# A change to a kernel

A Trainium2 kernel in raw Bass. Each change is traced through the code before it is run; then its result is given, and at the end why.

## The inputs

From the reference program:

~~~python
kernel_name = 'mk_metaformer_d2_conv_nchw96_d6ddd1'
~~~

The reference program's inputs, by name, type and shape:

~~~text
x: float32 [32, 96, 56, 56]
L0_conv_w_exp: float32 [576, 96]
L0_conv_g1: float32 [576]
L0_conv_b1: float32 [576]
L0_conv_m1: float32 [576]
L0_conv_v1: float32 [576]
L0_conv_w_dw: float32 [576, 1, 3, 3]
L0_conv_g2: float32 [576]
L0_conv_b2: float32 [576]
L0_conv_m2: float32 [576]
L0_conv_v2: float32 [576]
L0_conv_w_se1: float32 [24, 576]
L0_conv_b_se1: float32 [24]
L0_conv_w_se2: float32 [576, 24]
L0_conv_b_se2: float32 [576]
L0_conv_w_proj: float32 [96, 576]
L0_conv_g3: float32 [96]
L0_conv_b3: float32 [96]
L0_conv_m3: float32 [96]
L0_conv_v3: float32 [96]
L0_ffn_W1: float32 [384, 96]
L0_ffn_b1: float32 [384]
L0_ffn_W2: float32 [96, 384]
L0_ffn_b2: float32 [96]
L1_conv_w1: float32 [96, 96]
L1_conv_b1: float32 [96]
L1_conv_w21: float32 [96, 96]
L1_conv_b21: float32 [96]
L1_conv_w22: float32 [96, 96]
L1_conv_b22: float32 [96]
L1_conv_w3: float32 [96, 96]
L1_conv_b3: float32 [96]
L1_conv_gn1_w: float32 [96]
L1_conv_gn1_b: float32 [96]
L1_conv_gn2_w: float32 [96]
L1_conv_gn2_b: float32 [96]
L1_ffn_W1: float32 [384, 96]
L1_ffn_b1: float32 [384]
L1_ffn_W2: float32 [96, 384]
L1_ffn_b2: float32 [96]
~~~

## The kernel

This version passes the check below. Parts that the changes do not touch are left out, as marked.

~~~python
import concourse.bass as bass
from concourse import mybir
fp32, fp16, fp8, i32 = mybir.dt.float32, mybir.dt.float16, mybir.dt.float8e5, mybir.dt.int32
ALU = mybir.AluOpType
ACT = mybir.ActivationFunctionType
NIMG, C, HH, WW = 32, 96, 56, 56
NPOS = HH * WW
ROWS = 7
NT = HH // ROWS
TW = ROWS * WW
MID, SEH = 576, 24
NCH = MID // 128
CW = MID - NCH * 128
NCK = NCH + 1
NDV = NCH - 1
AHEAD = 2
PH = 4
UNITS, SLOTS = 3, 4
NGR = (MID - NDV * 128) // 32
PW = WW + 2
TAPS = 9
HALF = HH // 2
NTH = HALF // ROWS
QH = HALF // PH
EROWS = QH + 1
XROWS = PH * (2 * QH + 1)
HID, NHC = 4 * C, 4 * C // 128
GP = WW + 1
GLEN = (HH + 2) * GP + 2
SW = ROWS * GP
VR, VW = 32, NPOS // 32
VT = VR // NT
QUAD = 32
SEEDS, ITERS = 3, 3
NEWT = 3 * ITERS
RSQRT_SEED = float(0x5F3759DF - ITERS * (1 << 23) - (1 << 31))
EPS_BN, EPS_LNC, EPS_LNT, EPS_GN = 1e-3, 1e-6, 1e-5, 1e-5
EPS_B = (EPS_LNT, EPS_LNC, EPS_LNT)
RING = 3
NQ = C // 32
PERIOD = 10000
TIMES = {
    "SP": {
        "load_x": (1832,), "rstd_a": (4902,), "fetch_a": (4931, 5374, 5857, 5900, 6400, 6627, 6900, 6929),
        "save_s": (5677, 6677, 6723, 6855, 7082, 7091, 7815, 8098), "texp 0": (8799, 9304, 10303, 10366),
        "texp 1": (11310, 11671, 11721, 12321), "texp 2": (13348, 13418, 13488, 13551),
        "fetch_s": (17458, 17933, 18453, 18458, 18703, 18742, 19029, 19049), "rstd 0": (20616,),
        "fetch 0": (20784, 20831, 20837, 20843, 21157, 21301, 21302, 21694), "rstd 1": (22328,),
        "fetch 1": (23260, 23290, 23343, 23381, 23422, 23460, 23664, 24595),
        "shift": (24665, 24876, 24982, 25058, 25721, 25722, 26264, 26463), "rstd 2": (28520,),
        "fetch 2": (28558, 28645, 28683, 28721, 29544, 30077, 30293, 30355),
        "store": (30260, 30746, 30809, 30936, 31085, 31161, 31687, 31821)},
    "PE": {
        "center_a": (2930, 3375, 3666, 3845, 3961, 3995, 3996, 4332),
        "var_a": (3849, 3859, 3904, 4073, 4097, 4335, 4336, 4364),
        "expand 0": (4853, 5512, 6134, 6250, 6252, 6330, 6871, 7379), "texp 0": (6825, 7264, 9741, 9748),
        "expand 1": (9717, 9794, 10020, 10610, 10846, 11218, 11556, 11586),
        "tconv 0": (10144, 10175, 10366, 10439), "texp 1": (10623, 10774, 10855, 11064),
        "tconv 1": (11286, 12720, 12732, 12931),
        "expand 2": (11680, 11776, 11786, 11908, 12142, 12300, 12700, 13244),
        "texp 2": (12910, 12979, 13135, 13185), "tconv 2": (13285, 13293, 13549, 13565), "se1": (16104,),
        "se2": (16249,), "proj": (16959, 17245, 18111, 18371, 18743, 19027, 19118, 19481),
        "center 0": (17920, 18618, 18664, 18783, 19245, 19269, 19345, 19725),
        "var 0": (18224, 18950, 19026, 19276, 19320, 19439, 19788, 20048),
        "up 0": (20590, 20691, 20820, 20999, 21106, 21313, 21736, 21751),
        "down 0": (20895, 21070, 21285, 21468, 21775, 21812, 21914, 22130),
        "center 1": (21198, 21342, 21717, 21788, 21901, 22051, 22192, 22285),
        "var 1": (21301, 21882, 21898, 21969, 22002, 22247, 22316, 22492),
        "conv1": (23128, 23220, 23267, 23280, 23352, 23553, 23686, 23799), "gn 0": (23891,),
        "combo": (24379, 24390, 24475, 24764, 25147, 25452, 25664, 26125),
        "fold": (24412, 24606, 25058, 25389, 25481, 26025, 26580, 26807), "gn 1": (26897,), "gn_weights": (27054,),
        "conv3": (27269, 27378, 27421, 27431, 27445, 27554, 27627, 27656),
        "center 2": (27342, 27444, 27451, 27595, 27692, 27896, 27902, 28087),
        "var 2": (27561, 27593, 27629, 27662, 27904, 27977, 28134, 28192),
        "up 1": (28932, 29089, 29395, 29645, 29904, 29955, 30150, 30276),
        "down 1": (29306, 29371, 29844, 30061, 30210, 30287, 30534, 30893)},
    "ACT": {
        "center_a": (3485, 3805, 3930, 4351, 4378, 4548, 4596, 4650),
        "expand 0": (6378, 6780, 6997, 7100, 7119, 7160, 7222, 7725), "texp 0": (7251, 7299, 9535, 9633),
        "silu2 0": (9468, 11523), "expand 1": (9508, 9893, 9929, 10551, 10751, 11101, 11648, 11677),
        "tconv 0": (10085, 10155, 10238, 10511), "texp 1": (10563, 10604, 10929, 10941),
        "tconv 1": (11611, 12565, 12823, 13054),
        "expand 2": (11794, 11926, 12012, 12099, 12492, 12547, 12613, 13259),
        "texp 2": (12890, 12957, 13020, 13053), "tconv 2": (13317, 13414, 13522, 13740), "silu2 1": (13568, 15111),
        "silu2 2": (15691, 16435), "se1": (16781,), "se3": (17081,),
        "center 0": (18314, 18522, 18606, 18654, 18957, 19185, 19453, 19722),
        "up 0": (20539, 20595, 20669, 20760, 21031, 21664, 21674, 21954),
        "quant 0": (20620, 20725, 20935, 21087, 21665, 21874, 22049, 22110),
        "down 0": (20780, 20974, 21142, 21612, 21871, 21986, 22243, 22370),
        "center 1": (21062, 21527, 21699, 22036, 22103, 22330, 22481, 22487),
        "conv1": (23102, 23136, 23231, 23444, 23504, 23673, 23742, 23780), "gelu1": (24516, 24920, 24926, 24944),
        "combo": (25176, 25335, 25376, 25414, 25883, 26039, 26540, 26805),
        "fold": (25278, 25839, 25946, 26117, 26395, 26634, 27208, 27210),
        "center 2": (27415, 27791, 27840, 28151, 28221, 28266, 28312, 28313),
        "up 1": (28783, 28817, 29461, 29488, 29721, 29760, 29974, 30095),
        "quant 1": (28883, 29012, 29470, 29636, 29854, 30087, 30187, 30414),
        "down 1": (29201, 29327, 29696, 29841, 30089, 30260, 30503, 30688)},
    "DVE": {
        "rstd_a": (4562,), "norm_a": (4688, 5183, 5364, 5669, 5951, 6083, 6315, 6746),
        "dw 0 0": (7077, 7355, 7798, 7838, 8090, 8167, 8442, 8730, 9009),
        "dw 0 1": (9411, 9665, 9728, 9762, 10489, 10889, 11068, 11263, 11389),
        "dw 1 0": (11390, 11529, 11692, 11791, 11927, 12015, 12234, 12474, 12573),
        "dw 1 1": (12592, 12739, 12740, 12771, 12786, 12994, 13087, 13121, 13604),
        "dw 2 0": (13684, 13954, 14444, 14454, 14463, 14662, 14672, 14681, 14689),
        "dw 2 1": (14841, 14914, 14949, 15049, 15131, 15208, 15227, 15507, 15613), "se2": (16447,),
        "se3": (16491,), "x1": (17306, 17733, 18175, 18354, 18720, 18735, 19002, 19329), "rstd 0": (19808,),
        "norm 0": (20453, 20716, 20806, 20891, 20919, 21149, 21471, 21642),
        "quant 0": (20896, 20897, 21085, 21378, 21533, 21766, 21879, 22067),
        "add 0": (21271, 21379, 21500, 21592, 21878, 21940, 22330, 22364), "rstd 1": (22484,),
        "norm 1": (22762, 22770, 22800, 22914, 23023, 23172, 23762, 23773),
        "stats": (23021, 23252, 23434, 23633, 24011, 24040, 24050, 24211), "gn 0": (24236,),
        "sum": (25868, 26122, 26191, 26273, 26318, 26492, 26551, 26599), "gn 1": (26707,), "gn_weights": (27007,),
        "x2": (27258, 27377, 27481, 27586, 27684, 27745, 27801, 27916), "rstd 2": (28296,),
        "norm 2": (28378, 28562, 28718, 28794, 29241, 29352, 29799, 29815),
        "quant 1": (28495, 28955, 29252, 29541, 29770, 30051, 30060, 30369),
        "add 1": (29194, 29242, 30058, 30155, 30192, 30802, 30858, 31244)},
    "POOL": {
        "norm_a": (12718, 12775, 12862, 12887, 12912, 13053, 16342, 17167), "gn 0": (27816,)},
}
LEAD = {
    1: ("load_x", "center_a", "var_a", "rstd_a", "fetch_a", "norm_a", "save_s", "expand 0", "expand 1", "dw 0 0", "dw 0 1"),
    0: ("expand 2", "dw 1 0", "dw 1 1", "dw 2 0", "dw 2 1", "silu2 0", "silu2 1", "silu2 2", "texp 0", "texp 1",
        "texp 2", "tconv 0", "tconv 1", "tconv 2", "se1", "se2", "se3", "fetch_s", "proj", "x1", "center 0", "var 0",
        "rstd 0"),
    -2: ("fetch 2", "norm 2", "up 1", "quant 1", "down 1", "add 1", "store"),
}
WHOLE = ("load_x", "rstd_a", "rstd", "se1", "se2", "se3", "gn", "gn_weights")
USES_RING = ("center_a", "center", "expand", "texp", "tconv", "se1", "se2", "proj", "down", "fold")
def lead_of(family):
    return next((lead for lead, families in LEAD.items() if family in families), -1)
def timetable():
    plan = {engine: [] for engine in TIMES}
    for engine, families in TIMES.items():
        for family, times in families.items():
            name, *index = family.split()
            for t, time in enumerate(times):
                step = (name, *map(int, index)) if name in WHOLE else (name, *map(int, index), t)
                plan[engine] += [(PERIOD * m + time, m - lead_of(family), step) for m in range(NIMG)]
        plan[engine].sort()
    return plan
def with_banks():
    plan = timetable()
    read_at = {(i, step): time for engine in ("DVE", "ACT") for time, i, step in plan[engine]
               if engine == "ACT" or step[0] in ("x1", "se2")}
    last = {bank: None for bank in range(RING)}
    free = {bank: bank - PERIOD * NIMG for bank in range(RING)}
    sums = {}
    bank_of = {}
    out = {"PE": []}
    for _, i, step in plan["PE"]:
        bank = prev = None
        if step[0] in USES_RING:
            bank = min(free, key=lambda b: free[b])
            prev = last[bank]
            last[bank] = (step, i)
            reader = ("x1", step[1]) if step[0] == "proj" else step
            bank_of[i, reader] = bank
            free[bank] = read_at[i, reader]
        elif step[0] in ("var", "var_a") and step[-1] == 0:
# ... lines 160 to 166 left out
def program(nc, x, w, out, s_dram, var_dram):
    sb = nc.alloc_sbuf_tensor
    XFULL = [sb(f"x{n}", [128, NPOS], fp32) for n in range(2)]
    X = [buf[0:C, :] for buf in XFULL]
    XCA = sb("xc_a", [128, XROWS * WW], fp32)
    Hm = [sb(f"mid{n}", [128, PW * PW], fp32) for n in range(2)]
    ACC0 = [sb(f"conv0_{n}", [128, HALF * WW], fp32) for n in range(3)]
    ACC = [None] + [sb(f"conv{k}", [128, NPOS], fp32) for k in range(1, NCH)]
    ACC4 = sb("conv4", [128, HALF * WW], fp32)
    EB = sb("phases", [128, SLOTS, EROWS * PW], fp32)
    FB = sb("phases_on", [128, SLOTS, QH * PW], fp32)
    SQA = [sb(f"sq_a{n}", [128, TW], fp32) for n in range(2)]
    RA = [sb(f"r_a{n}", [C, TW], fp32) for n in range(2)]
    XN8 = [sb(f"xn8_{n}", [128, TW], fp8) for n in range(2)]
    XC0 = sb("xc_0", [C, NPOS], fp32)
    GFULL = sb("g", [128, GLEN], fp32)
    G = GFULL[0:C, :]
    XCB = G[:, 0:NPOS]
    SH = [sb(f"shifted{n}", [128, 4, SW], fp32) for n in range(2)]
    n16, n8 = NHC * TW, NHC * TW // 2
    HB = sb("hidden", [128, n16 + n8], fp32)
# ... lines 188 to 192 left out
    T = [buf[:, 0:NQ * TW].rearrange("p (m n) -> p m n", m=NQ) for buf in (T0, HB)]
    Y2 = [sb(f"ffn_out{n}", [C, TW], fp16) for n in range(2)]
    SQB = [sb(f"sq_b{n}", [128, TW], fp32) for n in range(2)]
    RB = [sb(f"r_b{n}", [C, TW], fp32) for n in range(2)]
    WEXP = sb("w_exp", [128, MID], fp32)
    BN = sb("bn", [128, 4, NCK], fp32)
    SCB = sb("bn_affine", [128, 2, NCK], fp32)
    WDW = sb("w_dw", [128, NDV, TAPS], fp32)
    WT = sb("w_phase", [128, NGR * 3 * 2], fp32)
    BSE2 = sb("b_se2", [128, NCK], fp32)
    WP = sb("w_proj", [128, NCK + 1, C], fp32)
    WPS = sb("w_proj_gated", [128, NCK + 1, C], fp32)
    SE1 = sb("w_se1", [128, NCK, SEH], fp32)
    SE2 = XFULL[0][C:C + SEH, 0:NCK * 128]
    BSE1 = XFULL[0][C:C + SEH, NCK * 128:NCK * 128 + 1]
    S1 = XFULL[0][C:C + SEH, NCK * 128 + 1:NCK * 128 + 2]
    BN3 = sb("bn3", [C, 4], fp32)
    B3 = sb("bn3_bias", [C, 1], fp32)
    TWZ = sb("w_toeplitz", [128, NGR * 3 * 2, 32], fp32)
    CEN = sb("centering", [128, C], fp32)
    MEAN = sb("mean_w", [C, C], fp32)
    ROW = sb("row_select", [128, NT - 1 + QUAD], fp32)
    WL1 = sb("w_l1", [128, 4, C], fp32)
    VL1 = sb("v_l1", [C, 8], fp32)
    WC = sb("w_combo", [128, 2, C], fp32)
    FOLD = sb("fold", [128, 32], fp32)
    W3S = sb("w3_scaled", [128, C], fp32)
    W1Q = sb("w1_q", [128, 2, HID], fp8)
    W2Q = sb("w2_q", [128, 2, NHC, C], fp8)
    B1Q = sb("b1_q", [128, 2, NHC], fp32)
    B2Q = sb("b2_q", [C, 2], fp32)
    SUMS = sb("pool_sums", [128, 2 * NDV + PH * UNITS], fp32)
    GATE = sb("gate", [128, 3, NCK], fp32)
    V = {th: sb(f"var_{th}", [VT * QUAD, VW], fp32) for th in "ab"}
    Y = {th: sb(f"rstd_{th}", [VT * QUAD, VW], fp32) for th in "ab"}
    TMP = {th: sb(f"newton_{th}", [VT * QUAD, VW], fp32) for th in "ab"}
    ST = sb("bn_stats", [C, NT, 6], fp32)
    GN = sb("gn_small", [C, 12], fp32)
    AG_M, AG_V, MU, DV, EV, GV, GY, GT, GA, GC, GM, B3C = range(12)
    ring = [nc.alloc_psum_tensor(f"bank{n}", [128, 512], fp32) for n in range(RING)]
    small_a, small_b = (nc.alloc_psum_tensor(f"sums_{th}", [128, 512], fp32) for th in "ab")
    PB = nc.alloc_psum_tensor("b_banks", [128, 3, 512], fp32)
    VPS = {"a": small_a[:, 0:VW], "c": small_a[:, 128:128 + VW], "b": small_b[:, 0:VW]}
    GNP = small_b[0:C, 400:404]
    names = """rows_cleared weights_loaded late_loaded constants_ready setup_dve setup_pool
        x_loaded centered_a squared_a varsummed_a seed_a rstd_a rstd_stored_a normed_a xplus_a s_stored
        expanded activated1 convolved activated2 t_expanded t_activated t_copied t_convolved t_activated2
        se_matmul se_scalar se_vector projected layer0_done
        centered_c squared_c varsummed_c seed_c rstd_c rstd_stored_c
        centered_b squared_b varsummed_b seed_b rstd_b rstd_stored_b normed_b
        up_done up_evacuated biased quantised down_done down_evacuated down_biased ffn_added
        conv1_done conv1_evacuated stats_done gn_vector gn_matmul gn_rstd gn_affine g_padded gelu1_done
        combos_done gelus_done folded z_stored w3_scaled conv3_done conv3_added""".split()
    sem = {n: nc.alloc_semaphore(n) for n in names}
    rstd_loaded = {th: [nc.alloc_semaphore(f"rstd_loaded_{th}{n}") for n in range(2)] for th in "ab"}
    s_loaded = [nc.alloc_semaphore(f"s_loaded{n}") for n in range(2)]
    shifted = [nc.alloc_semaphore(f"shifted{n}") for n in range(2)]
    stored = [nc.alloc_semaphore(f"stored{t}") for t in range(NT)]
    N_EXP = NDV * NT
    N_TE, N_TC = UNITS * SLOTS, UNITS * PH
    N_COPY = 2 * SLOTS
    N_DW = NDV * 2 * TAPS
    N_SHIFT = 5
    GN_V, GN_P = 7, 3
    def at(count):
        return max(count, 0)
    def tile(buf, t, p=C):
        return buf[0:p, t * TW:(t + 1) * TW]
    def conv(k, h, parity):
        return ACC[k][:, h * HALF * WW:(h + 1) * HALF * WW] if k else ACC0[2 if h else parity][:, :]
    def xc_tile(t, p=C):
        return XCA[0:p, WW + t * TW:WW + (t + 1) * TW]
    def xc_phase(s, h):
        return XCA[:, :].rearrange("p (q s w) -> p s q w", s=PH, w=WW)[:, s, QH * h:QH * h + EROWS, :]
    def slot_of(u, p):
        return (p, u) if u < 2 else (SLOTS + p % 2, p // 2)
    def phase_rows(buf, p, q, c):
        return buf[:, p, :].rearrange("p (q w) -> p q w", w=PW)[:, 0:q, c:c + WW]
    def conv_rows(u, r):
        half = conv(NDV, u, 0) if u < 2 else ACC4[:, :]
        return half.rearrange("p (q r w) -> p r q w", r=PH, w=WW)[:, r, :, :]
    def mid_rows(n, r, rows, c=1):
        return Hm[n][:, :].rearrange("p (h w) -> p h w", w=PW)[:, r:r + rows, c:c + WW]
    def g_rows(r, rows):
        a = (r + 1) * GP + 1
        return G[:, a:a + rows * GP].rearrange("p (h w) -> p h w", w=GP)[:, :, 0:WW]
    def g_pads():
        return G[:, 2 * GP:2 * GP + HH * GP].rearrange("p (h w) -> p h w", w=GP)[:, :, 0:1]
    def rows(ap):
        return ap.rearrange("p (h w) -> p h w", w=WW)
    def wait_sums(pe, prev):
        if prev is None:
            return
        (name, *a), i = prev
        if name == "var_a":
            pe.wait_ge(sem["seed_a"], at(3 * (i + 1) + 1))
        elif a[0] == 0:
            pe.wait_ge(sem["seed_c"], at(3 * i + 1))
        else:
            pe.wait_ge(sem["seed_b"], at(3 * (2 * (i - 1) + a[0] - 1) + 1))
    def wait_bank(pe, prev):
        if prev is None:
            return
        (name, *a), i = prev
        if name == "center_a":
            pe.wait_ge(sem["squared_a"], at(NT * (i + 1) + a[0] + 1))
        elif name == "center":
            L, t = a
            pe.wait_ge(sem["squared_b" if L else "squared_c"], at(NT * (2 * (i - 1) + L - 1 if L else i) + t + 1))
        elif name == "expand":
            k, t = a
            pe.wait_ge(sem["activated1"], at(N_EXP * (i + (k < AHEAD)) + NT * k + t + 1))
        elif name == "texp":
            pe.wait_ge(sem["t_activated"], at(N_TE * i + SLOTS * a[0] + a[1] + 1))
        elif name == "tconv":
            pe.wait_ge(sem["t_activated2"], at(N_TC * i + PH * a[0] + a[1] + 1))
        elif name == "down":
            pe.wait_ge(sem["down_evacuated"], at(NT * (2 * (i - 1 - a[0]) + a[0]) + a[1] + 1))
        elif name == "fold":
            pe.wait_ge(sem["z_stored"], at(NT * (i - 1) + a[0] + 1))
        elif name == "se1":
            pe.wait_ge(sem["se_scalar"], at(2 * i + 1))
        elif name == "se2":
            pe.wait_ge(sem["se_vector"], at(3 * i + 1))
        elif name == "proj":
            pe.wait_ge(sem["layer0_done"], at(NT * i + a[0] + 1))
    def vector_newton(y, v, tmp, s, base):
        n = 0
        for it in range(ITERS):
            if n:
                nc.vector.wait_ge(sem[s], at(base + n))
            nc.vector.scalar_tensor_tensor(out=tmp, in0=y, scalar=float(4 ** (ITERS - it)), in1=y,
                                           op0=ALU.mult, op1=ALU.mult).then_inc(sem[s], 1)
            nc.vector.wait_ge(sem[s], at(base + n + 1))
            nc.vector.tensor_tensor(tmp, tmp, v, ALU.mult).then_inc(sem[s], 1)
            nc.vector.wait_ge(sem[s], at(base + n + 2))
            nc.vector.scalar_tensor_tensor(out=y, in0=tmp, scalar=-3.0, in1=y,
                                           op0=ALU.add, op1=ALU.mult).then_inc(sem[s], 1)
            n += 3
    def vector_seed(y, v, s, base):
        nc.vector.wait_ge(sem[s], at(base + 1))
        nc.vector.tensor_scalar(y.bitcast(i32), v.bitcast(i32), 1, None, ALU.logical_shift_right)\
            .then_inc(sem[s], 1)
        nc.vector.wait_ge(sem[s], at(base + 2))
        nc.vector.tensor_scalar(y.bitcast(i32), y.bitcast(i32), -1.0, RSQRT_SEED, ALU.mult, ALU.add)\
            .then_inc(sem[s], 1)
    def sync_steps(sp):
        def rstd_out(th, bufs, count):
            sp.wait_ge(sem[f"rstd_{th}"], at(NEWT * count))
            dram = var_dram[th]
            slices = dram.rearrange("(t j c) -> j t c", t=NT, j=VT)
            for j in range(VT):
                sp.dma_start(slices[j, :, :], Y[bufs][QUAD * j:QUAD * j + NT, :])\
                    .then_inc(sem[f"rstd_stored_{th}"], 16)
        def rstd_in(row, t, stored_rows, buf, normed, norm_before):
            if t == 0:
                sp.wait_ge(sem[f"rstd_stored_{row}"], at(16 * VT * stored_rows))
            sp.wait_ge(sem[normed], at(norm_before))
            sp.dma_start(buf[:, :], var_dram[row][t * TW:(t + 1) * TW].partition_broadcast(C))\
                .then_inc(rstd_loaded["a" if row == "a" else "b"][t % 2], 16)
        for i, (name, *arg), _, _ in plan["SP"]:
            a, b, e, n, parity = i, i - 1, i - 2, i + 1, i % 2
            XA, XB = X[parity], X[1 - parity]
            has_next = n < NIMG
            if name == "load_x":
                for t in range(NT):
                    sp.wait_ge(stored[t], at(16 * b))
                if n == 1:
                    sp.wait_ge(sem["constants_ready"], 1)
                sp.dma_start(XA[:, :], x[n, :, :]).then_inc(sem["x_loaded"], 16)
            elif name == "rstd_a":
                sp.wait_ge(sem["normed_a"], at(NT * n))
                rstd_out("a", "a", n + 1)
                sp.wait_ge(sem["layer0_done"], at(NT * a))
            elif name == "fetch_a":
                t = arg[0]
                rstd_in("a", t, n + 1, RA[t % 2], "normed_a", NT * n + t - 1 if t >= 2 else 0)
            elif name == "save_s":
                store_s(sp, n, arg[0], XA)
            elif name == "rstd":
                L = arg[0]
                if L == 0:
                    sp.wait_ge(sem["normed_b"], at(NT * (3 * a - 2)))
                    rstd_out("c", "a", a + 1)
                else:
                    sp.wait_ge(sem["normed_b"], at(NT * (3 * b + 2 * (L - 1))))
                    rstd_out("b", "b", 2 * b + L)
            elif name == "fetch":
                L, t = arg
                m = e if L == 2 else b
                rstd_in("b" if L else "c", t, 2 * m + L if L else m + 1, RB[t % 2], "normed_b",
                        NT * (3 * m + L) + t - 1)
            elif name == "texp":
                u, p = arg
                sp.wait_ge(sem["t_activated"], at(N_TE * a + SLOTS * u + p + 1))
                sp.dma_start(FB[0:64, p, :], EB[64:128, p, 0:QH * PW]).then_inc(sem["t_copied"], 16)
                sp.dma_start(FB[64:128, p, :], EB[0:64, p, PW:EROWS * PW]).then_inc(sem["t_copied"], 16)
            elif name == "shift":
                t = arg[0]
                if t == 0:
                    sp.wait_ge(sem["g_padded"], at(3 * (b + 1)))
                sp.wait_ge(sem["gelu1_done"], at(NT // 2 * b + min((ROWS * t + ROWS) // (2 * ROWS) + 1, NT // 2)))
                sp.wait_ge(sem["combos_done"], at(NQ * (NT * b + t - 1)))
                a0 = (ROWS * t + 1) * GP + 1
                buf = SH[t % 2]
                sp.dma_start(buf[32:64, :, :], G[32:64, a0:a0 + SW].unsqueeze(1).to_broadcast([32, 4, SW]))\
                    .then_inc(shifted[t % 2], 16)
                for g, d in ((0, -1), (2, 1)):
                    sp.dma_start(buf[32 * g:32 * g + 32, 0, :], G[32 * g:32 * g + 32, a0 - d:a0 - d + SW])\
                        .then_inc(shifted[t % 2], 16)
                    src = bass.AP(tensor=GFULL, offset=32 * g * GLEN + a0 - d * GP - d,
                                  ap=[[GLEN, 32], [d, 3], [1, SW]])
                    sp.dma_start(buf[32 * g:32 * g + 32, 1:4, :], src).then_inc(shifted[t % 2], 16)
            elif name == "fetch_s":
                t = arg[0]
                if t == 0:
                    sp.wait_ge(sem["s_stored"], at(16 * NT * (a + 1)))
                    if has_next:
                        sp.wait_ge(sem["normed_a"], at(NT * (n + 1)))
                load_s(sp, a, t)
            elif name == "store":
                t = arg[0]
                sp.wait_ge(sem["ffn_added"], at(2 * NT * e + NT + t + 1))
                sp.dma_start(out[e, :, t * TW:(t + 1) * TW], tile(XA, t)).then_inc(stored[t], 16)
    def store_s(sp, n, t, XA):
        sp.wait_ge(sem["xplus_a"], at(NT * n + t + 1))
        sp.dma_start(s_dram[n, :, t * TW:(t + 1) * TW], tile(XA, t)).then_inc(sem["s_stored"], 16)
    def load_s(sp, a, t):
        sp.wait_ge(sem["layer0_done"], at(NT * a + t - 1 if t >= 2 else 0))
        sp.dma_start(RA[t % 2][:, :], s_dram[a, :, t * TW:(t + 1) * TW]).then_inc(s_loaded[t % 2], 16)
    def tensor_steps(pe):
        mm = nc.tensor.matmul
        def columns(o, weights, x, start=True, stop=True):
            for j in range(0, weights.shape[-1], QUAD):
                last = mm(o[j:j + QUAD, :], weights[:, j:j + QUAD], x, start=start, stop=stop)
            return last
        def var_rows(th, t, sq):
            row = ROW[:, NT - 1 - t:NT - 1 - t + QUAD]
            for j in range(VT):
                last = mm(VPS[th][QUAD * j:QUAD * j + QUAD, :], row, sq[:, j * VW:(j + 1) * VW],
                          start=(t == 0), stop=(t == NT - 1))
            last.then_inc(sem[f"varsummed_{th}"], 1)
        for i, (name, *arg), bank, prev in plan["PE"]:
            a, b, e, n, parity = i, i - 1, i - 2, i + 1, i % 2
            XA, XB = X[parity], X[1 - parity]
            if name == "center_a":
                t = arg[0]
                if t == 0:
                    pe.wait_ge(sem["x_loaded"], at(16 * (n + 1)))
                wait_bank(pe, prev)
                columns(ring[bank][0:C, 0:TW], CEN[:, :], tile(XFULL[parity], t, 128))\
                    .then_inc(sem["centered_a"], 1)
            elif name == "var_a":
                t = arg[0]
                if t == 0:
                    wait_sums(pe, prev)
                pe.wait_ge(sem["squared_a"], at(NT * n + t + 1))
                var_rows("a", t, SQA[t % 2])
            elif name == "expand":
                k, t = arg
                pe.wait_ge(sem["normed_a"], at(NT * (n if k < AHEAD else a) + t + 1))
                wait_bank(pe, prev)
                columns(ring[bank][:, 0:TW], WEXP[:, 128 * k:128 * k + 128], xc_tile(t, 128))\
                    .then_inc(sem["expanded"], 1)
            elif name == "texp":
                u, p = arg
                group, h = slot_of(u, p)
                pe.wait_ge(sem["normed_a"], at(NT * a + (NT if h else NTH + 1)))
                wait_bank(pe, prev)
                m0 = NDV * 128 + 32 * group
                for q in range(PH):
                    last = mm(ring[bank][32 * q:32 * q + 32, 0:EROWS * WW], WEXP[:, m0:m0 + 32], xc_phase(q, h),
                              start=True, stop=True)
                last.then_inc(sem["t_expanded"], 1)
            elif name == "tconv":
                u, r = arg
                if r == 0:
                    pe.wait_ge(sem["t_activated"], at(N_TE * a + SLOTS * (u + 1)))
                elif r == 2:
                    pe.wait_ge(sem["t_copied"], at(16 * N_COPY * (UNITS * a + u + 1)))
                wait_bank(pe, prev)
                for dx in range(3):
                    for p in range(SLOTS):
                        g = slot_of(u, p)[0]
                        last = mm(ring[bank][32 * p:32 * p + 32, 0:TW], TWZ[:, (3 * g + dx) * 2 + r % 2, :],
                                  phase_rows(EB if r < 2 else FB, p, QH, dx), start=(dx == 0), stop=(dx == 2))
                last.then_inc(sem["t_convolved"], 1)
            elif name == "se1":
# ... lines 481 to 493 left out
            elif name == "proj":
# ... lines 495 to 499 left out
                for k in range(NCH):
                    columns(o, WPS[:, k, :], tile(conv(k, t // NTH, parity), t % NTH, 128), start=(k == 0), stop=False)
                columns(o, WPS[:, NCH + t // NTH, :], tile(ACC4, t % NTH, 128), start=False, stop=True)\
                    .then_inc(sem["projected"], 1)
            elif name == "center":
# ... lines 505 to 511 left out
                wait_bank(pe, prev)
                columns(ring[bank][0:C, 0:TW], CEN[:, :], tile(XFULL[1 - parity if L else parity], t, 128))\
                    .then_inc(sem["centered_b" if L else "centered_c"], 1)
            elif name == "var":
# ... lines 516 to 541 left out
            elif name == "conv1":
# ... lines 543 to 546 left out
                elif t >= 3:
                    pe.wait_ge(sem["conv1_evacuated"], at(NT * b + t - 2))
                columns(PB[0:C, t % 3, 0:TW], WL1[:, 0, :], tile(GFULL, t, 128))\
                    .then_inc(sem["conv1_done"], 1)
            elif name == "gn":
                q = 2 * b + arg[0]
                for n_, col in ((1, AG_M), (4, EV)):
# ... lines 554 to 580 left out
            elif name == "conv3":
# ... lines 582 to 585 left out
                if t >= 3:
                    pe.wait_ge(sem["conv3_added"], at(NT * b + t - 2))
                columns(PB[0:C, t % 3, 0:TW], W3S[:, :], tile(GFULL, t, 128))\
                    .then_inc(sem["conv3_done"], 1)
    def scalar_steps(act):
        f = nc.scalar.activation
        def center_out(src, xc, sq, s):
            f(xc, src, ACT.Copy)
            f(sq, src, ACT.Square).then_inc(sem[s], 1)
        for i, (name, *arg), bank, _ in plan["ACT"]:
            a, b, e, n, parity = i, i - 1, i - 2, i + 1, i % 2
            has_next = n < NIMG
            if name == "center_a":
                t = arg[0]
                if t == 0:
                    act.wait_ge(sem["expanded"], at(N_EXP * n))
                    act.wait_ge(sem["t_expanded"], at(N_TE * n))
                    act.wait_ge(sem["varsummed_c"], at(NT * a))
                    act.wait_ge(sem["xplus_a"], at(NT * n))
                act.wait_ge(sem["varsummed_a"], at(NT * n + t - 1))
                act.wait_ge(sem["centered_a"], at(NT * n + t + 1))
                center_out(ring[bank][0:C, 0:TW], xc_tile(t), SQA[t % 2][0:C, :], "squared_a")
            elif name == "expand":
                k, t = arg
# ... lines 610 to 646 left out
            elif name == "center":
                L, t = arg
                o = ring[bank][0:C, 0:TW]
                if L == 0:
                    if t == 0 and has_next:
                        act.wait_ge(sem["varsummed_a"], at(NT * (n + 1)))
                    act.wait_ge(sem["normed_b"], at(NT * 3 * (a - 1) + t + 1))
                    act.wait_ge(sem["varsummed_c"], at(NT * a + t - 1))
                    act.wait_ge(sem["centered_c"], at(NT * a + t + 1))
                    center_out(o, tile(XC0, t), SQA[t % 2][0:C, :], "squared_c")
                else:
                    q = 2 * b + L - 1
# ... lines 659 to 661 left out
                    act.wait_ge(sem["centered_b"], at(NT * q + t + 1))
                    center_out(o, tile(XCB, t), SQB[t % 2][0:C, :], "squared_b")
            elif name == "up":
                g, t = arg
# ... lines 666 to 701 left out
            elif name == "fold":
                t = arg[0]
                act.wait_ge(sem["folded"], at(NT * b + t + 1))
                f(tile(XCB, t), ring[bank][0:C, 0:TW], ACT.Copy).then_inc(sem["z_stored"], 1)
    def vector_steps(dve):
        v = nc.vector
        def seed(th, q, eps, bufs):
            dve.wait_ge(sem[f"varsummed_{th}"], at(NT * (q + 1)))
            dve.wait_ge(sem[f"rstd_{th}"], at(NEWT * q))
            dve.wait_ge(sem[f"rstd_stored_{th}"], at(16 * VT * q))
            s = f"seed_{th}"
            v.tensor_scalar(V[bufs][:, :], VPS[th], 1.0 / C, eps, ALU.mult, ALU.add).then_inc(sem[s], 1)
            vector_seed(Y[bufs][:, :], V[bufs][:, :], s, 3 * q)
            dve.wait_ge(sem[s], at(3 * (q + 1)))
            vector_newton(Y[bufs][:, :], V[bufs][:, :], TMP[bufs][:, :], f"rstd_{th}", NEWT * q)
        for i, (name, *arg), bank, _ in plan["DVE"]:
            a, b, e, n, parity = i, i - 1, i - 2, i + 1, i % 2
            XA, XB = X[parity], X[1 - parity]
            has_next = n < NIMG
            if name == "rstd_a":
                dve.wait_ge(sem["rstd_stored_c"], at(16 * VT * a))
                seed("a", n, EPS_LNC, "a")
            elif name == "norm_a":
                t = arg[0]
                dve.wait_ge(rstd_loaded["a"][t % 2], at(16 * (NT // 2 * n + t // 2 + 1)))
                v.tensor_tensor(xc_tile(t), xc_tile(t), RA[t % 2][:, :], ALU.mult)\
                    .then_inc(sem["normed_a"], 1)
            elif name == "dw":
                k, h, j = arg
# ... lines 731 to 757 left out
            elif name == "x1":
                t = arg[0]
                if t == 0 and has_next:
                    dve.wait_ge(sem["s_stored"], at(16 * NT * (n + 1)))
                if not has_next:
                    dve.wait_ge(stored[t], at(16 * (a - 1)))
                dve.wait_ge(s_loaded[t % 2], at(16 * (NT // 2 * a + t // 2 + 1)))
                dve.wait_ge(sem["projected"], at(NT * a + t + 1))
                v.scalar_tensor_tensor(out=tile(XA, t), in0=ring[bank][0:C, 0:TW], scalar=B3[:, :],
                                       in1=RA[t % 2][:, :], op0=ALU.add, op1=ALU.add)\
                    .then_inc(sem["layer0_done"], 1)
            elif name == "rstd":
                L = arg[0]
                if L == 0:
                    if has_next:
                        dve.wait_ge(sem["rstd_stored_a"], at(16 * VT * (n + 1)))
                    seed("c", a, EPS_LNT, "a")
                else:
                    seed("b", 2 * b + L - 1, EPS_B[L], "b")
            elif name == "norm":
# ... lines 778 to 780 left out
                if L == 1:
                    v.tensor_tensor(tile(XCB, t), tile(XCB, t), RB[t % 2][:, :], ALU.mult)\
                        .then_inc(sem["normed_b"], 1)
                else:
                    dve.wait_ge(sem["up_done"], at(NT * (2 * m + L // 2) + t - 1))
                    v.tensor_tensor(XN8[t % 2][0:C, :], tile(XCB if L else XC0, t), RB[t % 2][:, :], ALU.mult,
                                    saturate=False).then_inc(sem["normed_b"], 1)
            elif name == "quant":
# ... lines 789 to 795 left out
            elif name == "add":
# ... lines 797 to 801 left out
                dve.wait_ge(sem["down_biased"], at(q + 1))
                v.tensor_tensor(tile(XA if g else XB, t), tile(XA if g else XB, t), Y2[t % 2][:, :], ALU.add)\
                    .then_inc(sem["ffn_added"], 1)
            elif name == "stats":
                t = arg[0]
                dve.wait_ge(sem["conv1_evacuated"], at(NT * b + t + 1))
                v.bn_stats(ST[:, t, :], g_rows(ROWS * t, ROWS)).then_inc(sem["stats_done"], 1)
            elif name == "gn":
                g = arg[0]
                q = 2 * b + g
                base = GN_V * q
                def col(c):
                    return GN[:, c:c + 1]
                def chained(k, ins):
                    ins.then_inc(sem["gn_vector"], 1)
                    dve.wait_ge(sem["gn_vector"], at(base + k))
# ... lines 818 to 833 left out
                dve.wait_ge(sem["gn_rstd"], at(NEWT * (q + 1)))
                gain = VL1[:, 4 + 2 * g:5 + 2 * g]
                offset = VL1[:, 5 + 2 * g:6 + 2 * g]
                v.tensor_tensor(col(GA), col(GY), gain, ALU.mult).then_inc(sem["gn_affine"], 1)
                dve.wait_ge(sem["gn_affine"], at(GN_P * q + 1))
                v.tensor_tensor(col(GT), col(GA), col(MU), ALU.mult).then_inc(sem["gn_affine"], 1)
                dve.wait_ge(sem["gn_affine"], at(GN_P * q + 2))
                v.tensor_tensor(col(GC), offset, col(GT), ALU.subtract).then_inc(sem["gn_affine"], 1)
            elif name == "gn_weights":
                dve.wait_ge(sem["gn_affine"], at(GN_P * (2 * b + 2)))
                v.tensor_scalar(W3S[0:C, :], WL1[0:C, 3, :], GN[:, GA:GA + 1], None, ALU.mult)\
                    .then_inc(sem["w3_scaled"], 1)
                dve.wait_ge(sem["gn_matmul"], at(5 * (b + 1)))
                v.tensor_tensor(GN[:, B3C:B3C + 1], GNP[:, 2:3], VL1[:, 3:4], ALU.add)\
                    .then_inc(sem["w3_scaled"], 1)
            elif name == "sum":
                t = arg[0]
                dve.wait_ge(sem["z_stored"], at(NT * b + t + 1))
                v.bn_stats(ST[:, t, :], tile(XCB, t)).then_inc(sem["stats_done"], 1)
            elif name == "x2":
                t = arg[0]
                dve.wait_ge(sem["conv3_done"], at(NT * b + t + 1))
                v.scalar_tensor_tensor(out=tile(XB, t), in0=PB[0:C, t % 3, 0:TW], scalar=GN[:, B3C:B3C + 1],
                                       in1=tile(XB, t), op0=ALU.add, op1=ALU.add)\
                    .then_inc(sem["conv3_added"], 1)
    def gpsimd_steps(pool):
        g = nc.gpsimd
        for i, (name, *arg), _, _ in plan["POOL"]:
            a, b, e, n, parity = i, i - 1, i - 2, i + 1, i % 2
            XA, XB = X[parity], X[1 - parity]
            if name == "gn" and arg[0] == 0:
                pool.wait_ge(sem["conv1_done"], at(NT * (b + 1)))
                g.memset(g_pads(), 0.0).then_inc(sem["g_padded"], 1)
                g.memset(G[:, 0:GP + 1], 0.0).then_inc(sem["g_padded"], 1)
                g.memset(G[:, GLEN - GP - 1:], 0.0).then_inc(sem["g_padded"], 1)
            elif name == "norm_a":
                t = arg[0]
                pool.wait_ge(sem["normed_a"], at(NT * n + t + 1))
                g.tensor_tensor(tile(XA, t), tile(XA, t), xc_tile(t), ALU.add).then_inc(sem["xplus_a"], 1)
    w1_raw = X[0][:, 0:2 * HID].rearrange("p (f n) -> p f n", f=2)
    w2_raw = ACC0[0][:, 0:2 * NHC * C].rearrange("p (f c n) -> p f c n", f=2, c=NHC)
    bn3_rows = ACC0[0][:, 600:600 + 2 * C]
    b1_raw = ACC0[0][:, 1000:1000 + 2 * NHC].rearrange("p (f c) -> p f c", f=2)
    b2_raw = X[0][:, 1000:1002]
    ident = ACC[1][:, 0:128]
    bn1_rows = ACC[3][0:C + 1, 0:4 * MID]
    gain1, offset1, mean1, var1 = (bn1_rows[:, MID * n:MID * n + MID] for n in range(4))
    root1, tmp1 = (ACC[1][0:C + 1, MID * n + 128:MID * n + MID + 128] for n in range(2))
    loads = [(WEXP[0:C, :], w["w_exp"]), (bn1_rows, w["bn1"].partition_broadcast(C + 1)), (WT[:, :], w["w_phase"]), (BN[:, :, :], w["bn"]), (WDW[:, :, :], w["w_dw"]),
             (BSE2[:, :], w["b_se2"]), (WP[:, 0:NCK, :], w["w_proj"]), (SE1[:, :, :], w["w_se1"]),
             (SE2, w["w_se2"]), (BSE1, w["b_se1"]), (BN3[:, :], w["bn3"]),
             (bn3_rows, w["bn3_gv"].partition_broadcast(128)), (WL1[0:C, :, :], w["w_l1"]),
             (VL1[:, :], w["v_l1"]), (WC[0:C + 1, :, :], w["w_combo"]), (w1_raw, w["w1"]), (w2_raw, w["w2"]), (b1_raw, w["b1"]),
             (b2_raw, w["b2"])]
    n_pool_setup = 9
    rv, ry, rt = (ACC[2][:, 256 * n:256 * n + NCK + 1 + C] for n in range(3))
    q8_tmp = Q8[0][:, 0, 0:2 * NHC]
    q8_tmp2 = Q8[1][0:C, 0, 0:2]
    def setup_vector(dve):
        v = nc.vector
        count = [0]
        def then(ins):
            count[0] += 1
            ins.then_inc(sem["setup_dve"], 1)
            dve.wait_ge(sem["setup_dve"], count[0])
        for buf in (*XFULL, *SQA, *SQB, *XN8, *SH, WEXP, CEN, WL1, WC, W3S, W1Q):
            then(v.memset(buf[(slice(C, 128),) + (slice(None),) * (len(buf.shape) - 1)], 0.0))
        v.memset(rv, 1.0).then_inc(sem["rows_cleared"], 1)
        dve.wait_ge(sem["rows_cleared"], 1)
        dve.wait_ge(sem["weights_loaded"], 16 * len(loads))
        then(v.tensor_scalar(rv[:, 0:NCK], BN[:, 3, :], 1.0, EPS_BN, ALU.mult, ALU.add))
        then(v.tensor_scalar(rv[0:C, NCK:NCK + 1], BN3[:, 3:4], 1.0, EPS_BN, ALU.mult, ALU.add))
        then(v.tensor_scalar(rv[:, NCK + 1:], bn3_rows[:, C:2 * C], 1.0, EPS_BN, ALU.mult, ALU.add))
        then(v.tensor_scalar(var1, var1, 1.0, EPS_BN, ALU.mult, ALU.add))
        for x, y, t in ((rv, ry, rt), (var1, root1, tmp1)):
            then(v.tensor_scalar(y.bitcast(i32), x.bitcast(i32), 1, None, ALU.logical_shift_right))
            then(v.tensor_scalar(y.bitcast(i32), y.bitcast(i32), -1.0, float(0x5F3759DF), ALU.mult, ALU.add))
            for _ in range(3):
                then(v.tensor_tensor(t, y, y, ALU.mult))
# ... lines 913 to 948 left out
        then(v.tensor_copy(q8_tmp2, b2_raw, saturate=False))
        v.tensor_copy(B2Q[:, :], q8_tmp2).then_inc(sem["constants_ready"], 1)
        dve.wait_ge(sem["constants_ready"], 1)
    def setup_gpsimd(pool):
        g = nc.gpsimd
        g.memset(CEN[0:C, :], -1.0 / C).then_inc(sem["setup_pool"], 1)
        g.memset(ident, 0.0).then_inc(sem["setup_pool"], 1)
        pool.wait_ge(sem["setup_pool"], 2)
        g.affine_select(out=CEN[0:C, :], in_=CEN[0:C, :], compare_op=ALU.not_equal, fill=1.0 - 1.0 / C,
                        base=0, pattern=[[-1, C]], channel_multiplier=1).then_inc(sem["setup_pool"], 1)
# ... lines 959 to 964 left out
        g.memset(Hm[1][:, :], 0.0).then_inc(sem["setup_pool"], 1)
        pool.wait_ge(sem["setup_pool"], n_pool_setup)
        g.memset(ROW[0:C, NT - 1:NT], 1.0).then_inc(sem["late_loaded"], 1)
        pool.wait_ge(sem["late_loaded"], 1)
    plan = with_banks()
    with nc.Block() as block:
        @block.sync
        def _(sp):
            sp.wait_ge(sem["rows_cleared"], 1)
            for dst, src in loads:
                sp.dma_start(dst, src).then_inc(sem["weights_loaded"], 16)
            sync_steps(sp)
            for t in range(NT):
                sp.wait_ge(stored[t], 16 * NIMG)
        @block.gpsimd
        def _(pool):
            setup_gpsimd(pool)
            pool.wait_ge(sem["constants_ready"], 1)
            gpsimd_steps(pool)
        @block.vector
        def _(dve):
            setup_vector(dve)
            dve.wait_ge(sem["late_loaded"], 1)
            vector_steps(dve)
        @block.scalar
        def _(act):
            act.wait_ge(sem["constants_ready"], 1)
            act.wait_ge(sem["late_loaded"], 1)
            scalar_steps(act)
        @block.tensor
        def _(pe):
            pe.wait_ge(sem["constants_ready"], 1)
            pe.wait_ge(sem["late_loaded"], 1)
            tensor_steps(pe)
def kernel(**inputs):
# ... lines 1000 to 1003 left out
    def chunks(v):
        full = v[:NCH * 128].reshape(NCH, 128, *v.shape[1:])
        last = np.concatenate([v[NCH * 128:]] * 2)[None]
        return np.ascontiguousarray(np.moveaxis(np.concatenate([full, last]), 0, 1))
    def phases(v):
        t = np.zeros((PH, 32, NGR, 3, 2), np.float32)
        taps = v.reshape(NGR, 32, 3, 3).transpose(1, 0, 2, 3)
        for r in range(2):
            for dy in range(3):
                t[r + dy, :, :, :, r] = taps[:, :, dy, :]
        return t.reshape(128, NGR * 3 * 2)
# ... lines 1015 to 1040 left out
    ap = {n: nc.dram_tensor(f"in_{n}", v.shape, fp32, kind="ExternalInput").ap() for n, v in arrays.items()}
    out = nc.dram_tensor("out", (NIMG, C, NPOS), fp32, kind="ExternalOutput").ap()
    s_dram = nc.dram_tensor("x_plus_norm", (NIMG, C, NPOS), fp32).ap()
    var_dram = {th: nc.dram_tensor(f"rstd_row_{th}", (NPOS,), fp32).ap() for th in "abc"}
# ... lines 1045 to 1048 left out
~~~

## The check

Each version is built for the chip and then run in the instruction-level simulator with its race detector on. The run must end, and the outputs must be finite and agree with the reference within bounds. A version can fail by a data race, a semaphore race, a deadlock, NaN or inf, wrong values, a read of memory that it has not written, or a refusal by the build. The simulator fills memory that was never written with NaN and refuses most reads of bytes that still belong to an earlier tile. The race detector takes semaphore waits and drains, with what follows from them, as order. Queue order serves between TensorE's matmuls and transposes, except in the row-tile case below; on another engine it does not order a compute instruction's write after an earlier compute instruction's read, whatever the distance. It also counts as data races, when nothing orders them, two engines on one PSUM bank and 32-partition quadrant, reads included; two matmuls from different row tiles of one tiling mode into one bank and quadrant; and two Pool instructions in which different Q7 cores both read or both write the same 16 partitions, the cores being counted from each operand's start partition. A wait on an engine's compute instruction covers its earlier compute instructions. Most reads of SBUF or PSUM bytes last written under another tensor's name are refused, padding included.

## Change 1, to the kernel above

~~~diff
--- before.py
+++ after.py
@@ -235,7 +235,7 @@
     VPS = {"a": small_a[:, 0:VW], "c": small_a[:, 128:128 + VW], "b": small_b[:, 0:VW]}
     GNP = small_b[0:C, 400:404]
     names = """rows_cleared weights_loaded late_loaded constants_ready setup_dve setup_pool
-        x_loaded centered_a squared_a varsummed_a seed_a rstd_a rstd_stored_a normed_a xplus_a s_stored
+        centered_a squared_a varsummed_a seed_a rstd_a rstd_stored_a normed_a xplus_a s_stored
         expanded activated1 convolved activated2 t_expanded t_activated t_copied t_convolved t_activated2
         se_matmul se_scalar se_vector projected layer0_done
         centered_c squared_c varsummed_c seed_c rstd_c rstd_stored_c
@@ -245,6 +245,7 @@
         combos_done gelus_done folded z_stored w3_scaled conv3_done conv3_added""".split()
     sem = {n: nc.alloc_semaphore(n) for n in names}
     rstd_loaded = {th: [nc.alloc_semaphore(f"rstd_loaded_{th}{n}") for n in range(2)] for th in "ab"}
+    x_loaded = [nc.alloc_semaphore(f"x_loaded{t}") for t in range(NT)]
     s_loaded = [nc.alloc_semaphore(f"s_loaded{n}") for n in range(2)]
     shifted = [nc.alloc_semaphore(f"shifted{n}") for n in range(2)]
     stored = [nc.alloc_semaphore(f"stored{t}") for t in range(NT)]
@@ -355,11 +356,11 @@
             XA, XB = X[parity], X[1 - parity]
             has_next = n < NIMG
             if name == "load_x":
+                if n == 1:
+                    sp.wait_ge(sem["constants_ready"], 1)
                 for t in range(NT):
                     sp.wait_ge(stored[t], at(16 * b))
-                if n == 1:
-                    sp.wait_ge(sem["constants_ready"], 1)
-                sp.dma_start(XA[:, :], x[n, :, :]).then_inc(sem["x_loaded"], 16)
+                    sp.dma_start(tile(XA, t), x[n, :, t * TW:(t + 1) * TW]).then_inc(x_loaded[t], 16)
             elif name == "rstd_a":
                 sp.wait_ge(sem["normed_a"], at(NT * n))
                 rstd_out("a", "a", n + 1)
@@ -437,8 +438,7 @@
             XA, XB = X[parity], X[1 - parity]
             if name == "center_a":
                 t = arg[0]
-                if t == 0:
-                    pe.wait_ge(sem["x_loaded"], at(16 * (n + 1)))
+                pe.wait_ge(x_loaded[t], at(16 * (n + 1)))
                 wait_bank(pe, prev)
                 columns(ring[bank][0:C, 0:TW], CEN[:, :], tile(XFULL[parity], t, 128))\
                     .then_inc(sem["centered_a"], 1)
~~~

### Trace

1. The hunks in order.
 - `names` loses `x_loaded`.
 - A list `x_loaded` of NT semaphores is added.
 - `load_x` moves the `constants_ready` wait first, then for each t waits on `stored[t]` and loads tile t of `XA` instead of all of it.
 - `center_a` waits on `x_loaded[t]` for every t, not once at t == 0.

2. Names and count. NT = 56/7 = 8, TW = 392, NPOS = 3136. The list costs 8 semaphores and one is dropped. About 67 names plus 4 + 2 + 2 + 8 + 8 in lists gives about 91, against 256 in the Trainium skill's quick reference. The printed lines have no other use of `sem["x_loaded"]`. Parts of `kernel`, `scalar_steps`, `setup_gpsimd`, `setup_vector` and `with_banks` are left out.

3. Shapes. `tile(XA, t)` is `XA[0:96, 392t:392t+392]`; t = 7 ends at 3136. The source `x[n, :, 392t:392t+392]` is 96 by 392. The eight pieces are disjoint and cover what `x[n, :, :]` filled, so every byte of rows 0-95 is still written under the same tensor names.

4. First trips. For n = 0, i = -1 and parity = 1: the target is `X[1]`, and the waits are `at(-32)` = 0. For n = 1, i = 0: the target is `X[0]`, which held `w1_raw` and `b2_raw`. Is it overwritten before setup has read it? `constants_ready` is waited for before the first of the eight DMAs, and it is the last increment of `setup_vector`.

5. Middle trip, n = 10: i = 9, target `X[1]`, b = 8, waits `stored[t] >= 128`, meaning images 0 to 7. Image 7 last used `X[1]`. Its stores stand at period 10, times 260 to 1821, and `load_x` at 1832, so SP has issued all of them. Could tile t be overwritten while something other than its store still uses it? The store of tile t waited for `ffn_added` at 2*NT*e + NT + t + 1, the last add on that tile. Its earlier reader, `center 2` of tile t, lies upstream through norm, up and down. The printed users take one tile at a time. Tile t has no user left once `stored[t]` is reached.

6. Last trip, n = 31: waits `stored[t] >= 16 * 29`, images 0 to 28. SP has issued exactly those, so every wait can be met.

7. Reads. The matmul of `center_a` t reads partitions 0-127 of tile t. Rows 0-95 come from DMA t, and PE waits for `x_loaded[t] >= 16 * (n + 1)`. Each DMA adds 16 and only the full count is used, as the Trainium skill's DMA page asks. Rows 96-127 come from the setup memset and, in buffer 0, from the `SE2` and `BSE1` loads; `constants_ready` covers them.

8. `S1` is column 641 of `XFULL[0]`, inside tile 1, and is rewritten by the scalar engine. Did the old single wait order that? The write depends on PE's `se1`, at 16104 in image a's period, or 6104 of period n. That comes after `center_a` ends at 4332 on PE, whose matmuls complete in program order. The previous write feeds PE's `se2`, queued before this `center_a`. The waits for those steps are in left-out lines, but the changed hunks do not touch them, and `x_loaded` never carried this order.

9. Other readers of the load. Pool's `norm_a` reads `XA` tile t after `normed_a`. That descends from `rstd_loaded`, `rstd_a` and `varsummed_a` at NT*(n + 1), hence from all eight `center_a` steps. It therefore inherits all eight load waits. `x1` overwrites `X[a % 2]` only after `s_stored` at 16*NT*(n + 1), or for the last image after explicit `stored[t]` waits.

10. Lost order. `x_loaded[0]` no longer implies completed stores of tiles 1-7. Does PE or the scalar engine use that at t = 0? They write a ring bank, `XCA` and `SQA`, none of which a store reads. SP's `ffn_added` waits still precede load 0.

11. Semaphore races. Could the increment for image n + 1 reach `x_loaded[t]` before PE's wait for n is over? SP waits in `save_s` for `xplus_a` up to NT*n + 8 at times 5677-8098, before the next load at 11832. That count follows every `center_a` of n. One DMA per tile semaphore is in flight, so no other increment can meet the wait.

12. Weighing. No fault was found. The riskiest new access is the early overwrite of tile t while later tiles are still being stored; `sp.wait_ge(stored[t], at(16 * b))` directly before its DMA closes it. The forecast is a pass, with slight doubt left for unprinted uses.

Verdict before the run: it passes the check (chance of passing: 95 in 100).

### Result

The version passed the check. It also gave the right result on a Trainium2 chip.

## Why change 1 passed

A near version failed with a semaphore race:

~~~text
SemaphoreRace: PE (I-43927) waits for semaphore $106 x_loaded >= 16, which can be met by Pool (I-7659) (incremented it to 16) and also by Pool (I-7669) (incremented it to 32): on hardware the wait may pass after either.
~~~

From that version to this one (the hunks that bear on the fault; 3 others are left out):

~~~diff
--- before.py
+++ after.py
@@ -42,5 +42,5 @@
 TIMES = {
     "SP": {
-        "rstd_a": (4902,), "fetch_a": (4931, 5374, 5857, 5900, 6400, 6627, 6900, 6929),
+        "load_x": (1832,), "rstd_a": (4902,), "fetch_a": (4931, 5374, 5857, 5900, 6400, 6627, 6900, 6929),
         "save_s": (5677, 6677, 6723, 6855, 7082, 7091, 7815, 8098), "texp 0": (8799, 9304, 10303, 10366),
         "texp 1": (11310, 11671, 11721, 12321), "texp 2": (13348, 13418, 13488, 13551),
@@ -116,6 +116,5 @@
         "add 1": (29194, 29242, 30058, 30155, 30192, 30802, 30858, 31244)},
     "POOL": {
-        "norm_a": (12718, 12775, 12862, 12887, 12912, 13053, 16342, 17167), "gn 0": (27816,),
-        "load_x": (1832,)},
+        "norm_a": (12718, 12775, 12862, 12887, 12912, 13053, 16342, 17167), "gn 0": (27816,)},
 }
 LEAD = {
@@ -356,5 +356,11 @@
             XA, XB = X[parity], X[1 - parity]
             has_next = n < NIMG
-            if name == "rstd_a":
+            if name == "load_x":
+                if n == 1:
+                    sp.wait_ge(sem["constants_ready"], 1)
+                for t in range(NT):
+                    sp.wait_ge(stored[t], at(16 * b))
+                    sp.dma_start(tile(XA, t), x[n, :, t * TW:(t + 1) * TW]).then_inc(x_loaded[t], 16)
+            elif name == "rstd_a":
                 sp.wait_ge(sem["normed_a"], at(NT * n))
                 rstd_out("a", "a", n + 1)
@@ -866,10 +871,4 @@
                 pool.wait_ge(sem["normed_a"], at(NT * n + t + 1))
                 g.tensor_tensor(tile(XA, t), tile(XA, t), xc_tile(t), ALU.add).then_inc(sem["xplus_a"], 1)
-            elif name == "load_x":
-                for t in range(NT):
-                    pool.wait_ge(stored[t], at(16 * b))
-                if n == 1:
-                    pool.wait_ge(sem["constants_ready"], 1)
-                g.dma_start(XA[:, :], x[n, :, :]).then_inc(sem["x_loaded"], 16)
     w1_raw = X[0][:, 0:2 * HID].rearrange("p (f n) -> p f n", f=2)
     w2_raw = ACC0[0][:, 0:2 * NHC * C].rearrange("p (f c n) -> p f c n", f=2, c=NHC)
~~~

The delicate point is semaphore reuse between images. PE waits `pe.wait_ge(x_loaded[t], at(16 * (n + 1)))`. For n = 0 that is 16, and the next load of the tile raises the same semaphore to 32. The load of n = 1 waits only for `stored[t] >= 0` and `constants_ready`, neither of which follows a `center_a`.

What keeps it right is the place of `load_x` on SP. Between 1832 and 11832 that queue holds `rstd_a`, whose `rstd_out` waits for `rstd_a >= 9`. This descends from `varsummed_a >= 8`, hence from all eight `center_a` steps of image 0. The `save_s` waits on `xplus_a` up to 8 follow from the same steps. So every wait for 16 is over before a second increment is issued.

The near version put `load_x` on Pool. There the load of n = 1 (11832) stood ahead of image 0's first `norm_a` (12718), so no Pool wait on image 0's work came between the two loads. Its message says so: PE's wait for 16 can be met by Pool I-7659 (to 16) or I-7669 (to 32). The rule is the checker's, from the message. The DMA page of the Trainium skill gives the same hazard for two DMAs in flight on one semaphore.

Splitting into `x_loaded[t]` alone would likely not cure that order on Pool (not run). From n = 3 on, the overwrite of `XA` is covered by `stored[t]` before each DMA.

The trace in hindsight. The forecast was right. Step 11 decided it: SP's `save_s` waits between two loads put every `center_a` of image n before the next increment, which is the order the near version lacked. Step 2's "about 67 names" and "about 91" recount to 66 and 90, harmless against 256. Step 5's buffers, times and count of 128, and step 6's images 0 to 28, hold on recount. Step 4's claim about the producer of `constants_ready`, and step 8 on `S1`, rested partly on left-out lines; the run shows no deadlock and no race there. Step 12 ranked the early overwrite of a tile as the riskiest access, while the near version's failure shows that the reuse of the load semaphore was the closer risk.

To carry over. When a load that increments one semaphore for successive images is split or moved to another queue, check that the issuing queue itself waits, between two loads, on something that follows the consumer's wait for the first, or the first load's own increment.
